# A change to a kernel

A Trainium2 kernel in raw Bass. Each change is traced through the code before it is run; then its result is given, and at the end why.

## The inputs

From the reference program:

~~~python
kernel_name = 'mk_adj_resnorm_d2_adj_r2_0d8848'
_drawn_inputs = setup_inputs
def setup_inputs(seed: int=0):
    np.random.seed(seed)
    _w = jnp.asarray
    def _rec_inputs():
        import jax
        import jax.numpy as jnp
        _gk = jax.random.key(seed)
        x = -0.0005207 + 1.001 * jax.random.normal(jax.random.fold_in(_gk, 1), (4096, 128), jnp.float32)
        _a = jax.random.bernoulli(jax.random.fold_in(_gk, 2), 0.00195312, (4096, 4096))
        _a = jnp.logical_or(_a, jnp.swapaxes(_a, -1, -2))
        _a = jnp.logical_or(_a, jnp.eye(4096, dtype=bool))
        _af = _a.astype(jnp.float32)
        _af = _af * jax.random.uniform(jax.random.fold_in(_gk, 3), (4096, 4096), jnp.float32, 0.05, 5.41998)
        adj = _af
        return (x, adj)
    x, adj = _rec_inputs()
    def _L0_gnn_setup():
        import jax, jax.numpy as jnp
        import numpy as np
        N = 4096
        C = 128
        key = jax.random.key(seed)
        k1, k2, k3 = jax.random.split(key, 3)
        x = jax.random.normal(k1, (N, C), dtype=jnp.float32)
        evals = jax.random.uniform(k2, (N,), dtype=jnp.float32)
        evecs = jax.random.normal(k3, (N, N), dtype=jnp.float32)
        t = jnp.ones((1,), dtype=jnp.float32)
        return {'x': x, 'evals': evals, 'evecs': evecs, 't': t}
    _L0_gnn_all = _L0_gnn_setup()
    _L0_gnn_in = {k: v for k, v in _L0_gnn_all.items() if k in ('evals', 't')}
    del _L0_gnn_all
    def _L1_gnn_setup():
        import jax, jax.numpy as jnp
        import numpy as np
        N = 4096
        F_IN = 128
        F_OUT = 128
        key = jax.random.key(seed)
        k1, k2, k3, k4 = jax.random.split(key, 4)
        x = jax.random.normal(k1, (N, F_IN), dtype=jnp.float32)
        adj = jax.random.uniform(k2, (N, N), dtype=jnp.float32)
        bound = 1.0 / np.sqrt(F_IN)
        W = jax.random.uniform(k3, (F_OUT, F_IN), minval=-bound, maxval=bound, dtype=jnp.float32)
        b = jax.random.uniform(k4, (F_OUT,), minval=-bound, maxval=bound, dtype=jnp.float32)
        return {'x': x, 'adj': adj, 'W': W, 'b': b}
    _L1_gnn_all = _L1_gnn_setup()
    _L1_gnn_in = {k: v for k, v in _L1_gnn_all.items() if k in ('W', 'b')}
    del _L1_gnn_all
    return {'x': x, 'adj': adj, 'L0_gnn_evals': _L0_gnn_in['evals'], 'L0_gnn_t': _L0_gnn_in['t'], 'L1_gnn_W': _L1_gnn_in['W'], 'L1_gnn_b': _L1_gnn_in['b']}
def setup_inputs(seed=0):
    import zlib
    import numpy as np
    out = dict(_drawn_inputs(seed))
    spreads = {}
    factors = {}
    for name, (base, spread) in spreads.items():
        noise = np.random.default_rng([zlib.crc32(name.encode()), seed]).standard_normal(out[name].shape)
        drawn = base * np.exp(spread * noise) if base else spread * noise
        out[name] = jnp.asarray(drawn.astype(out[name].dtype))
    for name, factor in factors.items():
        out[name] = (out[name] * factor).astype(out[name].dtype)
    return out
~~~

## The kernel

This version passes the check below.

~~~python
import concourse.bass as bass
from concourse import mybir
from contextlib import ExitStack
def spectral_gcn_kernel(
    nc: bass.Bass,
    x: bass.AP,
    adj: bass.AP,
    adj_t: bass.AP,
    evals: bass.AP,
    t: bass.AP,
    w_t: bass.AP,
    b: bass.AP,
    out: bass.AP,
):
    fp32 = mybir.dt.float32
    fp32r = mybir.dt.float32r
    ALU = mybir.AluOpType
    ACT = mybir.ActivationFunctionType
    P = nc.NUM_PARTITIONS
    N, C = x.shape
    TILES = N // P
    BANKS = 8
    BANK = N // BANKS
    GROUP = BANK // P
    GROUPS = TILES // GROUP
    RAW = 8
    ROUNDS = TILES // RAW
    HALVES = 2
    HALF = N // HALVES
    HALF_BANKS = BANKS // HALVES
    UNITS = TILES * HALVES
    HIGHS = 4
    LOWS = 2
    STAT = GROUP
    X_AT = 3
    EVAC = 2
    NORMS = 4
    EARLY = 2 * RAW
    TURN_LAG = 2
    SPLITS_AT = (3, 7)
    EPS = 1e-5
    x_v = x.rearrange("(t p) c -> p t c", p=P)
    out_v = out.rearrange("(t p) c -> p t c", p=P)
    ctx = ExitStack()
    with ctx:
        def sb(name, shape, dt=fp32):
            return ctx.enter_context(nc.sbuf_tensor(name, shape, dt))
        def sem(name):
            return ctx.enter_context(nc.semaphore(name))
        raw = [sb(f"raw{s}", [P, N]) for s in range(RAW)]
        high = [sb(f"high{s}", [P, HALF], fp32r) for s in range(HIGHS)]
        low = [sb(f"low{s}", [P, HALF], fp32r) for s in range(LOWS)]
        stat_row = [sb(f"stat_row{s}", [P, C]) for s in range(2)]
        stat_high = [sb(f"stat_high{s}", [P, C], fp32r) for s in range(STAT)]
        stat_low = [sb(f"stat_low{s}", [P, C], fp32r) for s in range(STAT)]
        nodes = sb("nodes", [P, TILES, C])
        evac = [sb(f"evac{s}", [P, BANK]) for s in range(EVAC)]
        identity = sb("identity", [P, P])
        w_t_sb = sb("w_t_sb", [C, C])
        bias_row = sb("bias_row", [P, C])
        evals_sb = sb("evals_sb", [P, TILES])
        t_sb = sb("t_sb", [P, 1])
        t_eff = sb("t_eff", [P, 1])
        decay = sb("decay", [P, TILES])
        coefs = sb("coefs", [P, TILES])
        row_parts = sb("row_parts", [P, TILES, HALVES])
        row_sum = sb("row_sum", [P, TILES])
        row_zero = sb("row_zero", [P, TILES])
        row_safe = sb("row_safe", [P, TILES])
        row_keep = sb("row_keep", [P, TILES])
        row_pow = sb("row_pow", [P, TILES])
        d_inv = sb("d_inv", [P, TILES])
        minus_half = sb("minus_half", [P, TILES])
        stats = sb("stats", [P, NORMS, GROUP, 6])
        moments = sb("moments", [P, NORMS, GROUP, 2])
        minus_mean = sb("minus_mean", [P, NORMS, GROUP])
        var_eps = sb("var_eps", [P, NORMS, GROUP])
        rstd = sb("rstd", [P, NORMS, GROUP])
        shift = sb("shift", [P, NORMS, GROUP])
        psum = [ctx.enter_context(nc.psum_tensor(f"bank{k}", [P, BANK], fp32)) for k in range(BANKS)]
        x_loaded = sem("x_loaded")
        x_rest_loaded = sem("x_rest_loaded")
        x_back = [sem(f"x_back{s}") for s in range(2)]
        small_loaded = sem("small_loaded")
        weights_loaded = sem("weights_loaded")
        raw_loaded = [[sem(f"raw_loaded{s}_{h}") for h in range(HALVES)] for s in range(RAW)]
        high_ready = sem("high_ready")
        low_ready = sem("low_ready")
        stat_ready = sem("stat_ready")
        products_done = sem("products_done")
        constants_ready = sem("constants_ready")
        decay_step = sem("decay_step")
        coefs_ready = sem("coefs_ready")
        bank_done = sem("bank_done")
        evacuated = sem("evacuated")
        turned = sem("turned")
        bank_read = sem("bank_read")
        row_step = sem("row_step")
        row_pow_ready = sem("row_pow_ready")
        d_inv_ready = sem("d_inv_ready")
        norm_step = sem("norm_step")
        var_ready = sem("var_ready")
        rstd_ready = sem("rstd_ready")
        normed = sem("normed")
        bias_added = sem("bias_added")
        result_ready = sem("result_ready")
        stored = sem("stored")
        block = ctx.enter_context(nc.Block())
        def first_tile(pas):
            return RAW if pas == 1 else 0
        def turn_order(pas):
            first = first_tile(pas + 1) // GROUP
            return [first] + [k for k in range(BANKS) if k != first]
        def tiles_of(k):
            return slice(k * GROUP, (k + 1) * GROUP)
        def loop(engine, start, end, tiles, body):
            with engine.Fori(start, end) as i:
                for m in range(tiles):
                    body(i, m, i * tiles + m)
        def peeled(start, end, tiles, body):
            for j in range(start, end):
                body(j // tiles, j % tiles, j)
        @block.sync
        def _(sp):
            def load(source, pas, m, j, row):
                for h in range(HALVES):
                    if not (pas == 0 and isinstance(j, int)):
                        sp.wait_ge(low_ready, (j + (pas * TILES - RAW)) * HALVES + h + 1)
                    cols = slice(h * HALF, (h + 1) * HALF)
                    sp.dma_start(raw[m][:, cols], source[bass.ds(row, P), cols]).then_inc(raw_loaded[m][h], 16)
            sp.dma_start(nodes[:, tiles_of(0), :], x_v[:, tiles_of(0), :]).then_inc(x_loaded, 16)
            peeled(0, X_AT, RAW, lambda i, m, j: load(adj, 0, m, j, j * P))
            sp.dma_start(nodes[:, GROUP:TILES, :], x_v[:, GROUP:TILES, :]).then_inc(x_rest_loaded, 16)
            peeled(X_AT, RAW, RAW, lambda i, m, j: load(adj, 0, m, j, j * P))
            loop(sp, 1, ROUNDS, RAW, lambda i, m, j: load(adj, 0, m, j, j * P))
            loop(sp, 0, ROUNDS - 1, RAW, lambda i, m, j: load(adj_t, 1, m, j, (j + RAW) * P))
            for m in range(RAW):
                load(adj_t, 1, m, TILES - RAW + m, m * P)
            sp.wait_ge(stat_ready, 2 * TILES)
            retained = slice(0, RAW)
            sp.dma_start(nodes[:, retained, :], x_v[:, retained, :]).then_inc(x_back[0], 16)
            sp.dma_start(nodes[:, RAW:TILES, :], x_v[:, RAW:TILES, :]).then_inc(x_back[1], 16)
            loop(sp, 1, ROUNDS, RAW, lambda i, m, j: load(adj_t, 2, m, j, j * P))
            for k in range(BANKS):
                sp.wait_ge(result_ready, k + 1)
                sp.dma_start(out_v[:, tiles_of(k), :], nodes[:, tiles_of(k), :]).then_inc(stored, 16)
            sp.wait_ge(stored, 16 * BANKS)
        @block.scalar
        def _(act):
            act.dma_start(evals_sb[:, :], evals).then_inc(small_loaded, 16)
            act.dma_start(t_sb[:, :], t.partition_broadcast(P)).then_inc(small_loaded, 16)
            act.dma_start(w_t_sb[:, :], w_t).then_inc(weights_loaded, 16)
            act.dma_start(bias_row[:, :], b.partition_broadcast(P)).then_inc(weights_loaded, 16)
            act.wait_ge(decay_step, 2)
            act.activation(coefs[:, :], decay[:, :], ACT.Exp).then_inc(coefs_ready, 1)
            def split_high(pas, i, m, j, halves=range(HALVES)):
                very_first = pas == 0 and isinstance(j, int)
                filled = (1, 1 + ROUNDS, 2 * ROUNDS)[pas] + i
                for h in halves:
                    act.wait_ge(raw_loaded[m][h], 16 * filled)
                    slot = (m * HALVES + h) % HIGHS
                    u = (j + pas * TILES) * HALVES + h
                    if not (very_first and u < HIGHS):
                        act.wait_ge(products_done, u - (HIGHS - 1))
                    piece = raw[m][:, h * HALF:(h + 1) * HALF]
                    if pas == 0:
                        act.activation(high[slot][:, :], piece, ACT.Copy,
                                       accum_out=row_parts[:, bass.ds(j, 1), h]).then_inc(high_ready, 1)
                    else:
                        act.activation(high[slot][:, :], piece, ACT.Copy).then_inc(high_ready, 1)
            def evacuate(pas):
                for n, k in enumerate(turn_order(pas)):
                    c = pas * BANKS + n
                    h, behind = divmod(n, HALF_BANKS)
                    if behind == HALF_BANKS - 1:
                        act.wait_ge(products_done, (pas + 1) * UNITS - HALVES + h + 1)
                    else:
                        act.wait_ge(bank_done, (pas * HALVES + h) * (HALF_BANKS - 1) + behind + 1)
                    if c >= EVAC:
                        act.wait_ge(turned, c - EVAC + 1)
                    act.activation(evac[c % EVAC][:, :], psum[k][:, :], ACT.Copy).then_inc(evacuated, 1)
            def normalise(c, k):
                act.wait_ge(rstd_ready, c + 1)
                for m in range(GROUP):
                    rows = nodes[:, k * GROUP + m, :]
                    last = act.activation(rows, rows, ACT.Identity, bias=shift[:, c % NORMS, m:m + 1],
                                          scale=rstd[:, c % NORMS, m:m + 1])
                return last
            peeled(0, RAW, RAW, lambda i, m, j: split_high(0, i, m, j))
            loop(act, 1, ROUNDS, RAW, lambda i, m, j: split_high(0, i, m, j))
            split_high(1, 0, 0, 0, halves=[0])
            evacuate(0)
            split_high(1, 0, 0, 0, halves=[1])
            peeled(1, RAW, RAW, lambda i, m, j: split_high(1, i, m, j))
            loop(act, 1, ROUNDS, RAW, lambda i, m, j: split_high(1, i, m, j))
            split_high(2, 0, 0, 0, halves=[0])
            evacuate(1)
            split_high(2, 0, 0, 0, halves=[1])
            for j in range(1, EARLY):
                split_high(2, j // RAW, j % RAW, j)
                k, rest = divmod(j, 2)
                if rest == 0 and k < BANKS:
                    normalise(k, k).then_inc(normed, 1)
            loop(act, EARLY // RAW, ROUNDS, RAW, lambda i, m, j: split_high(2, i, m, j))
            evacuate(2)
            for k in range(BANKS):
                normalise(BANKS + k, k).then_inc(result_ready, 1)
        @block.tensor
        def _(pe):
            def product(k, stationary, part, start=False, stop=False):
                cols = slice((k % HALF_BANKS) * BANK, (k % HALF_BANKS + 1) * BANK)
                return pe.matmul(psum[k][:, :], stationary[:, :], part[:, cols], start=start, stop=stop)
            def products(pas, m, j, first=False):
                pe.wait_ge(stat_ready, j + (pas * TILES + 1))
                for h in range(HALVES):
                    u = (j + pas * TILES) * HALVES + h
                    high_slot, low_slot = (m * HALVES + h) % HIGHS, (m * HALVES + h) % LOWS
                    banks = range(h * HALF_BANKS, (h + 1) * HALF_BANKS)
                    if first and pas:
                        pe.wait_ge(bank_read, (pas - 1) * BANKS + (h + 1) * HALF_BANKS)
                    pe.wait_ge(high_ready, u + 1)
                    for k in banks:
                        product(k, stat_low[m], high[high_slot], start=first)
                    for k in banks:
                        product(k, stat_high[m], high[high_slot])
                    pe.wait_ge(low_ready, u + 1)
                    for k in banks:
                        mm = product(k, stat_high[m], low[low_slot])
                    mm.then_inc(products_done, 1)
            def turn(pas, n):
                k, c = turn_order(pas)[n], pas * BANKS + n
                pe.wait_ge(evacuated, c + 1)
                for m in range(GROUP):
                    cols = slice(m * P, (m + 1) * P)
                    if pas < 2:
                        mm = pe.transpose(psum[k][:, cols], evac[c % EVAC][:, cols], identity[:, :])
                    else:
                        mm = pe.matmul(psum[k][:, cols], evac[c % EVAC][:, cols], w_t_sb[:, :],
                                       start=True, stop=True)
                mm.then_inc(turned, 1)
            def last_products(pas):
                m = GROUP - 1
                pe.wait_ge(stat_ready, (pas + 1) * TILES)
                for n, k in enumerate(turn_order(pas)):
                    h = n // HALF_BANKS
                    high_slot, low_slot = (m * HALVES + h) % HIGHS, (m * HALVES + h) % LOWS
                    u = (pas + 1) * UNITS - HALVES + h
                    if n % HALF_BANKS == 0:
                        pe.wait_ge(high_ready, u + 1)
                    product(k, stat_low[m], high[high_slot])
                    product(k, stat_high[m], high[high_slot])
                    if n % HALF_BANKS == 0:
                        pe.wait_ge(low_ready, u + 1)
                    mm = product(k, stat_high[m], low[low_slot], stop=True)
                    mm.then_inc(products_done if n % HALF_BANKS == HALF_BANKS - 1 else bank_done, 1)
                    if n >= TURN_LAG:
                        turn(pas, n - TURN_LAG)
                for n in range(BANKS - TURN_LAG, BANKS):
                    turn(pas, n)
            pe.wait_ge(constants_ready, 3)
            for pas in range(3):
                if pas == 2:
                    pe.wait_ge(weights_loaded, 32)
                peeled(0, GROUP, GROUP, lambda i, m, j: products(pas, m, j, first=(j == 0)))
                loop(pe, 1, GROUPS - 1, GROUP, lambda i, m, j: products(pas, m, j))
                peeled(TILES - GROUP, TILES - 1, GROUP, lambda i, m, j: products(pas, m, j))
                last_products(pas)
        @block.gpsimd
        def _(pool):
            pool.memset(minus_half[:, :], -0.5).then_inc(constants_ready, 1)
            pool.memset(identity[:, :], 0.0).then_inc(constants_ready, 1)
            pool.wait_ge(constants_ready, 2)
            pool.affine_select(out=identity[:, :], in_=identity[:, :], compare_op=ALU.not_equal, fill=1.0,
                               base=0, pattern=[[-1, P]], channel_multiplier=1)\
                .then_inc(constants_ready, 1)
            def split_stationary(pas, m, j):
                q = j + pas * TILES
                tile = j + first_tile(pas)
                if isinstance(tile, int):
                    tile %= TILES
                rows = nodes[:, bass.ds(tile, 1), :]
                flat = rows.rearrange("p a c -> p (a c)")
                pool.wait_ge(x_loaded, 16)
                if not (isinstance(j, int) and q < STAT):
                    pool.wait_ge(products_done, (q - (STAT - 1)) * HALVES)
                if pas == 2:
                    pool.tensor_tensor(stat_row[m % 2][:, :].unsqueeze(1), rows,
                                       d_inv[:, bass.ds(tile, 1)].unsqueeze(2).broadcast_to([P, 1, C]), ALU.mult)
                    pool.drain()
                    flat = stat_row[m % 2][:, :]
                pool.tensor_copy(stat_high[m][:, :], flat)
                pool.drain()
                pool.tensor_tensor(stat_low[m][:, :], flat, stat_high[m][:, :].bitcast(fp32), ALU.subtract)\
                    .then_inc(stat_ready, 1)
            def rstds(c):
                n = c % NORMS
                pool.wait_ge(var_ready, c + 1)
                if c - NORMS >= BANKS:
                    pool.wait_ge(result_ready, c - NORMS - BANKS + 1)
                elif c >= NORMS:
                    pool.wait_ge(normed, c - NORMS + 1)
                pool.tensor_scalar(minus_mean[:, n, :], moments[:, n, :, 0], -1.0, None, ALU.mult)
                pool.tensor_scalar(var_eps[:, n, :], moments[:, n, :, 1], EPS, None, ALU.add)
                pool.drain()
                pool.tensor_tensor(rstd[:, n, :], var_eps[:, n, :], minus_half[:, 0:GROUP], ALU.pow)
                pool.drain()
                pool.tensor_tensor(shift[:, n, :], minus_mean[:, n, :], rstd[:, n, :], ALU.mult)\
                    .then_inc(rstd_ready, 1)
            def add_bias(group):
                pool.drain()
                rows = nodes[:, bass.ds(group * GROUP, GROUP), :]
                pool.tensor_tensor(rows, rows, bias_row[:, :].unsqueeze(1).broadcast_to([P, GROUP, C]), ALU.add)\
                    .then_inc(bias_added, 1)
            pool.wait_ge(x_loaded, 16)
            peeled(0, GROUP, GROUP, lambda i, m, j: split_stationary(0, m, j))
            pool.wait_ge(x_rest_loaded, 16)
            loop(pool, 1, GROUPS, GROUP, lambda i, m, j: split_stationary(0, m, j))
            pool.wait_ge(bank_read, 1)
            peeled(0, GROUP, GROUP, lambda i, m, j: split_stationary(1, m, j))
            pool.wait_ge(bank_read, BANKS)
            loop(pool, 1, GROUPS - RAW // GROUP, GROUP, lambda i, m, j: split_stationary(1, m, j))
            pool.wait_ge(row_step, 4)
            pool.tensor_tensor(row_pow[:, :], row_safe[:, :], minus_half[:, :], ALU.pow).then_inc(row_pow_ready, 1)
            peeled(TILES - RAW, TILES, GROUP, lambda i, m, j: split_stationary(1, m, j))
            pool.wait_ge(d_inv_ready, 1)
            rstds(0)
            for j in range(EARLY):
                if j % GROUP == 0:
                    pool.wait_ge(normed, j // GROUP + 1)
                split_stationary(2, j % GROUP, j)
                k, rest = divmod(j, 2)
                if rest and k < BANKS and k:
                    rstds(k)
                if j % GROUP == GROUP - 1:
                    if j < GROUP:
                        pool.wait_ge(weights_loaded, 32)
                    add_bias(j // GROUP)
            pool.wait_ge(normed, BANKS)
            with pool.Fori(EARLY // GROUP, GROUPS) as i:
                for m in range(GROUP):
                    split_stationary(2, m, i * GROUP + m)
                add_bias(i)
            for k in range(BANKS):
                rstds(BANKS + k)
        @block.vector
        def _(dve):
            dve.wait_ge(small_loaded, 32)
            dve.tensor_scalar(t_eff[:, :], t_sb[:, :], 1e-8, -1.0, ALU.max, ALU.mult).then_inc(decay_step, 1)
            dve.wait_ge(decay_step, 1)
            dve.tensor_scalar(decay[:, :], evals_sb[:, :], t_eff[:, 0:1], None, ALU.mult).then_inc(decay_step, 1)
            def split_low(pas, m, j, h):
                u = (j + pas * TILES) * HALVES + h
                high_slot, low_slot = (m * HALVES + h) % HIGHS, (m * HALVES + h) % LOWS
                dve.wait_ge(high_ready, u + 1)
                if not (isinstance(j, int) and u < LOWS):
                    dve.wait_ge(products_done, u - (LOWS - 1))
                dve.tensor_tensor(low[low_slot][:, :], raw[m][:, h * HALF:(h + 1) * HALF],
                                  high[high_slot][:, :].bitcast(fp32), ALU.subtract).then_inc(low_ready, 1)
            def split_tile(pas, m, j):
                for h in range(HALVES):
                    split_low(pas, m, j, h)
            steps = [0]
            def step_done(instruction):
                instruction.then_inc(norm_step, 1)
                steps[0] += 1
                dve.wait_ge(norm_step, steps[0])
            def row_stats(c, rows):
                s = c % NORMS
                if c >= NORMS:
                    dve.wait_ge(rstd_ready, c - NORMS + 1)
                for m in range(GROUP):
                    last = dve.bn_stats(stats[:, s, m, :], rows[:, m, :])
                step_done(last)
                for m in range(GROUP):
                    last = dve.bn_aggr(moments[:, s, m, :], stats[:, s, m, :])
                last.then_inc(var_ready, 1)
            def bank(k):
                return psum[k][:, :].rearrange("p (m c) -> p m c", m=GROUP)
            def node_rows(k):
                return nodes[:, tiles_of(k), :]
            peeled(0, RAW, RAW, lambda i, m, j: split_tile(0, m, j))
            loop(dve, 1, ROUNDS, RAW, lambda i, m, j: split_tile(0, m, j))
            dve.wait_ge(coefs_ready, 1)
            dve.wait_ge(stat_ready, TILES)
            for n, k in enumerate(turn_order(0)):
                dve.wait_ge(turned, n + 1)
                dve.tensor_tensor(node_rows(k), bank(k),
                                  coefs[:, tiles_of(k)].unsqueeze(2).broadcast_to([P, GROUP, C]), ALU.mult)\
                    .then_inc(bank_read, 1)
                if n in SPLITS_AT:
                    split_low(1, 0, 0, SPLITS_AT.index(n))
            peeled(1, RAW, RAW, lambda i, m, j: split_tile(1, m, j))
            dve.tensor_tensor(row_sum[:, :], row_parts[:, :, 0], row_parts[:, :, 1], ALU.add).then_inc(row_step, 1)
            dve.wait_ge(row_step, 1)
            dve.tensor_scalar(row_zero[:, :], row_sum[:, :], 0.0, None, ALU.is_equal).then_inc(row_step, 1)
            dve.tensor_scalar(row_keep[:, :], row_sum[:, :], 0.0, None, ALU.not_equal).then_inc(row_step, 1)
            dve.wait_ge(row_step, 3)
            dve.tensor_tensor(row_safe[:, :], row_sum[:, :], row_zero[:, :], ALU.add).then_inc(row_step, 1)
            loop(dve, 1, ROUNDS, RAW, lambda i, m, j: split_tile(1, m, j))
            dve.wait_ge(row_pow_ready, 1)
            dve.tensor_tensor(d_inv[:, :], row_pow[:, :], row_keep[:, :], ALU.mult).then_inc(d_inv_ready, 1)
            dve.wait_ge(x_back[0], 16)
            for n, k in enumerate(turn_order(1)):
                if n == RAW // GROUP:
                    dve.wait_ge(x_back[1], 16)
                dve.wait_ge(turned, BANKS + n + 1)
                dve.tensor_tensor(node_rows(k), bank(k), node_rows(k), ALU.add).then_inc(bank_read, 1)
                if n == 0:
                    dve.wait_ge(bank_read, BANKS + 1)
                    row_stats(0, node_rows(0))
                if n == 2:
                    dve.wait_ge(rstd_ready, 1)
                    for m in range(GROUP):
                        last = dve.tensor_scalar(nodes[:, m, :], nodes[:, m, :], rstd[:, 0, m:m + 1],
                                                 shift[:, 0, m:m + 1], ALU.mult, ALU.add)
                    last.then_inc(normed, 1)
                if n in SPLITS_AT:
                    split_low(2, 0, 0, SPLITS_AT.index(n))
            dve.wait_ge(bank_read, 2 * BANKS)
            for j in range(1, EARLY):
                split_low(2, j % RAW, j, 0)
                k, rest = divmod(j + 1, 2)
                if rest == 0 and k < BANKS:
                    row_stats(k, node_rows(k))
                split_low(2, j % RAW, j, 1)
            loop(dve, EARLY // RAW, ROUNDS, RAW, lambda i, m, j: split_tile(2, m, j))
            dve.wait_ge(bias_added, BANKS)
            for k in range(BANKS):
                dve.wait_ge(turned, 2 * BANKS + k + 1)
                for m in range(GROUP):
                    tile = k * GROUP + m
                    last = dve.scalar_tensor_tensor(out=nodes[:, tile, :], in0=bank(k)[:, m, :],
                                                    scalar=d_inv[:, tile:tile + 1], in1=nodes[:, tile, :],
                                                    op0=ALU.mult, op1=ALU.add)
                step_done(last)
                row_stats(BANKS + k, node_rows(k))
def kernel(**inputs):
    import numpy as _np
    import concourse.bacc as _bacc
    from concourse import mybir as _mybir
    from concourse.bass_utils import run_bass_kernel_spmd as _run
    x, adj = _np.asarray(inputs["x"]), _np.asarray(inputs["adj"])
    n, c = x.shape
    partitions = 128
    laid_out = {
        "x": x,
        "adj": adj,
        "adj_t": adj.T,
        "evals": _np.asarray(inputs["L0_gnn_evals"]).reshape(n // partitions, partitions).T,
        "t": _np.asarray(inputs["L0_gnn_t"]),
        "w_t": _np.asarray(inputs["L1_gnn_W"]).T,
        "b": _np.asarray(inputs["L1_gnn_b"]),
    }
    nc = _bacc.Bacc("TRN2", target_bir_lowering=False, num_devices=1)
    arrays, args = {}, []
    for name, a in laid_out.items():
        a = _np.ascontiguousarray(a)
        arrays[f"in_{name}_dram"] = a
        args.append(nc.dram_tensor(f"in_{name}_dram", a.shape, _mybir.dt.from_np(a.dtype), kind="ExternalInput").ap())
    args.append(nc.dram_tensor("out_0_dram", (n, c), _mybir.dt.float32, kind="ExternalOutput").ap())
    spectral_gcn_kernel(nc, *args)
    r = _run(nc, [arrays], core_ids=[0])
    return r.results[0]["out_0_dram"]
~~~

## The check

Each version is built for the chip and then run in the instruction-level simulator with its race detector on. The run must end, and the outputs must be finite and agree with the reference within bounds. A version can fail by a data race, a semaphore race, a deadlock, NaN or inf, wrong values, a read of memory that it has not written, or a refusal by the build. The simulator fills memory that was never written with NaN and refuses most reads of bytes that still belong to an earlier tile.

## Change 1, to the kernel above

~~~diff
--- before.py
+++ after.py
@@ -37,7 +37,8 @@
     NORMS = 4
     EARLY = 2 * RAW
     TURN_LAG = 2
-    SPLITS_AT = (3, 7)
+    STAT_AT = (3, 5)
+    SPLITS_AT = ((3, 7), (5, 7))
     EPS = 1e-5
     x_v = x.rearrange("(t p) c -> p t c", p=P)
     out_v = out.rearrange("(t p) c -> p t c", p=P)
@@ -50,7 +51,6 @@
         raw = [sb(f"raw{s}", [P, N]) for s in range(RAW)]
         high = [sb(f"high{s}", [P, HALF], fp32r) for s in range(HIGHS)]
         low = [sb(f"low{s}", [P, HALF], fp32r) for s in range(LOWS)]
-        stat_row = [sb(f"stat_row{s}", [P, C]) for s in range(2)]
         stat_high = [sb(f"stat_high{s}", [P, C], fp32r) for s in range(STAT)]
         stat_low = [sb(f"stat_low{s}", [P, C], fp32r) for s in range(STAT)]
         nodes = sb("nodes", [P, TILES, C])
@@ -86,6 +86,7 @@
         raw_loaded = [[sem(f"raw_loaded{s}_{h}") for h in range(HALVES)] for s in range(RAW)]
         high_ready = sem("high_ready")
         low_ready = sem("low_ready")
+        stat_high_ready = sem("stat_high_ready")
         stat_ready = sem("stat_ready")
         products_done = sem("products_done")
         constants_ready = sem("constants_ready")
@@ -113,6 +114,11 @@
             return [first] + [k for k in range(BANKS) if k != first]
         def tiles_of(k):
             return slice(k * GROUP, (k + 1) * GROUP)
+        def stationary_rows(pas, j):
+            tile = j + first_tile(pas)
+            if isinstance(tile, int):
+                tile %= TILES
+            return nodes[:, bass.ds(tile, 1), :].rearrange("p a c -> p (a c)"), tile
         def loop(engine, start, end, tiles, body):
             with engine.Fori(start, end) as i:
                 for m in range(tiles):
@@ -168,6 +174,17 @@
                                        accum_out=row_parts[:, bass.ds(j, 1), h]).then_inc(high_ready, 1)
                     else:
                         act.activation(high[slot][:, :], piece, ACT.Copy).then_inc(high_ready, 1)
+            def stat_high_part(pas, m, j):
+                rows, tile = stationary_rows(pas, j)
+                act.wait_ge(x_loaded, 16)
+                if not (pas == 0 and isinstance(j, int) and j < STAT):
+                    act.wait_ge(products_done, (j + (pas * TILES - STAT + 1)) * HALVES)
+                scale = d_inv[:, bass.ds(tile, 1)] if pas == 2 else 1.0
+                act.activation(stat_high[m % STAT][:, :], rows, ACT.Copy, scale=scale)\
+                    .then_inc(stat_high_ready, 1)
+            def split_tile(pas, i, m, j):
+                stat_high_part(pas, m, j)
+                split_high(pas, i, m, j)
             def evacuate(pas):
                 for n, k in enumerate(turn_order(pas)):
                     c = pas * BANKS + n
@@ -179,6 +196,9 @@
                     if c >= EVAC:
                         act.wait_ge(turned, c - EVAC + 1)
                     act.activation(evac[c % EVAC][:, :], psum[k][:, :], ACT.Copy).then_inc(evacuated, 1)
+                    if pas < 2 and n == STAT_AT[pas]:
+                        act.wait_ge(*((bank_read, 1), (normed, 1))[pas])
+                        stat_high_part(pas + 1, 0, 0)
             def normalise(c, k):
                 act.wait_ge(rstd_ready, c + 1)
                 for m in range(GROUP):
@@ -186,22 +206,30 @@
                     last = act.activation(rows, rows, ACT.Identity, bias=shift[:, c % NORMS, m:m + 1],
                                           scale=rstd[:, c % NORMS, m:m + 1])
                 return last
-            peeled(0, RAW, RAW, lambda i, m, j: split_high(0, i, m, j))
-            loop(act, 1, ROUNDS, RAW, lambda i, m, j: split_high(0, i, m, j))
+            act.wait_ge(x_loaded, 16)
+            peeled(0, GROUP, RAW, lambda i, m, j: split_tile(0, i, m, j))
+            act.wait_ge(x_rest_loaded, 16)
+            peeled(GROUP, RAW, RAW, lambda i, m, j: split_tile(0, i, m, j))
+            loop(act, 1, ROUNDS, RAW, lambda i, m, j: split_tile(0, i, m, j))
             split_high(1, 0, 0, 0, halves=[0])
             evacuate(0)
             split_high(1, 0, 0, 0, halves=[1])
-            peeled(1, RAW, RAW, lambda i, m, j: split_high(1, i, m, j))
-            loop(act, 1, ROUNDS, RAW, lambda i, m, j: split_high(1, i, m, j))
+            act.wait_ge(bank_read, BANKS)
+            peeled(1, RAW, RAW, lambda i, m, j: split_tile(1, i, m, j))
+            loop(act, 1, ROUNDS - 1, RAW, lambda i, m, j: split_tile(1, i, m, j))
+            peeled(TILES - RAW, TILES, RAW, lambda i, m, j: split_tile(1, i, m, j))
             split_high(2, 0, 0, 0, halves=[0])
+            act.wait_ge(d_inv_ready, 1)
             evacuate(1)
             split_high(2, 0, 0, 0, halves=[1])
             for j in range(1, EARLY):
-                split_high(2, j // RAW, j % RAW, j)
+                act.wait_ge(normed, j // GROUP + 1)
+                split_tile(2, j // RAW, j % RAW, j)
                 k, rest = divmod(j, 2)
                 if rest == 0 and k < BANKS:
                     normalise(k, k).then_inc(normed, 1)
-            loop(act, EARLY // RAW, ROUNDS, RAW, lambda i, m, j: split_high(2, i, m, j))
+            act.wait_ge(normed, BANKS)
+            loop(act, EARLY // RAW, ROUNDS, RAW, lambda i, m, j: split_tile(2, i, m, j))
             evacuate(2)
             for k in range(BANKS):
                 normalise(BANKS + k, k).then_inc(result_ready, 1)
@@ -273,25 +301,6 @@
             pool.affine_select(out=identity[:, :], in_=identity[:, :], compare_op=ALU.not_equal, fill=1.0,
                                base=0, pattern=[[-1, P]], channel_multiplier=1)\
                 .then_inc(constants_ready, 1)
-            def split_stationary(pas, m, j):
-                q = j + pas * TILES
-                tile = j + first_tile(pas)
-                if isinstance(tile, int):
-                    tile %= TILES
-                rows = nodes[:, bass.ds(tile, 1), :]
-                flat = rows.rearrange("p a c -> p (a c)")
-                pool.wait_ge(x_loaded, 16)
-                if not (isinstance(j, int) and q < STAT):
-                    pool.wait_ge(products_done, (q - (STAT - 1)) * HALVES)
-                if pas == 2:
-                    pool.tensor_tensor(stat_row[m % 2][:, :].unsqueeze(1), rows,
-                                       d_inv[:, bass.ds(tile, 1)].unsqueeze(2).broadcast_to([P, 1, C]), ALU.mult)
-                    pool.drain()
-                    flat = stat_row[m % 2][:, :]
-                pool.tensor_copy(stat_high[m][:, :], flat)
-                pool.drain()
-                pool.tensor_tensor(stat_low[m][:, :], flat, stat_high[m][:, :].bitcast(fp32), ALU.subtract)\
-                    .then_inc(stat_ready, 1)
             def rstds(c):
                 n = c % NORMS
                 pool.wait_ge(var_ready, c + 1)
@@ -306,42 +315,10 @@
                 pool.drain()
                 pool.tensor_tensor(shift[:, n, :], minus_mean[:, n, :], rstd[:, n, :], ALU.mult)\
                     .then_inc(rstd_ready, 1)
-            def add_bias(group):
-                pool.drain()
-                rows = nodes[:, bass.ds(group * GROUP, GROUP), :]
-                pool.tensor_tensor(rows, rows, bias_row[:, :].unsqueeze(1).broadcast_to([P, GROUP, C]), ALU.add)\
-                    .then_inc(bias_added, 1)
-            pool.wait_ge(x_loaded, 16)
-            peeled(0, GROUP, GROUP, lambda i, m, j: split_stationary(0, m, j))
-            pool.wait_ge(x_rest_loaded, 16)
-            loop(pool, 1, GROUPS, GROUP, lambda i, m, j: split_stationary(0, m, j))
-            pool.wait_ge(bank_read, 1)
-            peeled(0, GROUP, GROUP, lambda i, m, j: split_stationary(1, m, j))
-            pool.wait_ge(bank_read, BANKS)
-            loop(pool, 1, GROUPS - RAW // GROUP, GROUP, lambda i, m, j: split_stationary(1, m, j))
             pool.wait_ge(row_step, 4)
             pool.tensor_tensor(row_pow[:, :], row_safe[:, :], minus_half[:, :], ALU.pow).then_inc(row_pow_ready, 1)
-            peeled(TILES - RAW, TILES, GROUP, lambda i, m, j: split_stationary(1, m, j))
-            pool.wait_ge(d_inv_ready, 1)
-            rstds(0)
-            for j in range(EARLY):
-                if j % GROUP == 0:
-                    pool.wait_ge(normed, j // GROUP + 1)
-                split_stationary(2, j % GROUP, j)
-                k, rest = divmod(j, 2)
-                if rest and k < BANKS and k:
-                    rstds(k)
-                if j % GROUP == GROUP - 1:
-                    if j < GROUP:
-                        pool.wait_ge(weights_loaded, 32)
-                    add_bias(j // GROUP)
-            pool.wait_ge(normed, BANKS)
-            with pool.Fori(EARLY // GROUP, GROUPS) as i:
-                for m in range(GROUP):
-                    split_stationary(2, m, i * GROUP + m)
-                add_bias(i)
-            for k in range(BANKS):
-                rstds(BANKS + k)
+            for c in range(2 * BANKS):
+                rstds(c)
         @block.vector
         def _(dve):
             dve.wait_ge(small_loaded, 32)
@@ -356,7 +333,19 @@
                     dve.wait_ge(products_done, u - (LOWS - 1))
                 dve.tensor_tensor(low[low_slot][:, :], raw[m][:, h * HALF:(h + 1) * HALF],
                                   high[high_slot][:, :].bitcast(fp32), ALU.subtract).then_inc(low_ready, 1)
+            def stat_low_part(pas, m, j):
+                rows, tile = stationary_rows(pas, j)
+                high_part = stat_high[m % STAT][:, :].bitcast(fp32)
+                dve.wait_ge(stat_high_ready, j + (pas * TILES + 1))
+                if pas == 2:
+                    low_part = dve.scalar_tensor_tensor(out=stat_low[m % STAT][:, :], in0=rows,
+                                                        scalar=d_inv[:, bass.ds(tile, 1)], in1=high_part,
+                                                        op0=ALU.mult, op1=ALU.subtract)
+                else:
+                    low_part = dve.tensor_tensor(stat_low[m % STAT][:, :], rows, high_part, ALU.subtract)
+                low_part.then_inc(stat_ready, 1)
             def split_tile(pas, m, j):
+                stat_low_part(pas, m, j)
                 for h in range(HALVES):
                     split_low(pas, m, j, h)
             steps = [0]
@@ -387,8 +376,10 @@
                 dve.tensor_tensor(node_rows(k), bank(k),
                                   coefs[:, tiles_of(k)].unsqueeze(2).broadcast_to([P, GROUP, C]), ALU.mult)\
                     .then_inc(bank_read, 1)
-                if n in SPLITS_AT:
-                    split_low(1, 0, 0, SPLITS_AT.index(n))
+                if n == STAT_AT[0]:
+                    stat_low_part(1, 0, 0)
+                if n in SPLITS_AT[0]:
+                    split_low(1, 0, 0, SPLITS_AT[0].index(n))
             peeled(1, RAW, RAW, lambda i, m, j: split_tile(1, m, j))
             dve.tensor_tensor(row_sum[:, :], row_parts[:, :, 0], row_parts[:, :, 1], ALU.add).then_inc(row_step, 1)
             dve.wait_ge(row_step, 1)
@@ -396,7 +387,8 @@
             dve.tensor_scalar(row_keep[:, :], row_sum[:, :], 0.0, None, ALU.not_equal).then_inc(row_step, 1)
             dve.wait_ge(row_step, 3)
             dve.tensor_tensor(row_safe[:, :], row_sum[:, :], row_zero[:, :], ALU.add).then_inc(row_step, 1)
-            loop(dve, 1, ROUNDS, RAW, lambda i, m, j: split_tile(1, m, j))
+            loop(dve, 1, ROUNDS - 1, RAW, lambda i, m, j: split_tile(1, m, j))
+            peeled(TILES - RAW, TILES, RAW, lambda i, m, j: split_tile(1, m, j))
             dve.wait_ge(row_pow_ready, 1)
             dve.tensor_tensor(d_inv[:, :], row_pow[:, :], row_keep[:, :], ALU.mult).then_inc(d_inv_ready, 1)
             dve.wait_ge(x_back[0], 16)
@@ -414,16 +406,27 @@
                         last = dve.tensor_scalar(nodes[:, m, :], nodes[:, m, :], rstd[:, 0, m:m + 1],
                                                  shift[:, 0, m:m + 1], ALU.mult, ALU.add)
                     last.then_inc(normed, 1)
-                if n in SPLITS_AT:
-                    split_low(2, 0, 0, SPLITS_AT.index(n))
+                if n == STAT_AT[1]:
+                    stat_low_part(2, 0, 0)
+                if n in SPLITS_AT[1]:
+                    split_low(2, 0, 0, SPLITS_AT[1].index(n))
             dve.wait_ge(bank_read, 2 * BANKS)
             for j in range(1, EARLY):
+                stat_low_part(2, j % RAW, j)
                 split_low(2, j % RAW, j, 0)
                 k, rest = divmod(j + 1, 2)
                 if rest == 0 and k < BANKS:
                     row_stats(k, node_rows(k))
                 split_low(2, j % RAW, j, 1)
-            loop(dve, EARLY // RAW, ROUNDS, RAW, lambda i, m, j: split_tile(2, m, j))
+            dve.wait_ge(weights_loaded, 32)
+            with dve.Fori(EARLY // RAW, ROUNDS) as i:
+                for m in range(RAW):
+                    split_tile(2, m, i * RAW + m)
+                    if m % 2:
+                        group = (i - EARLY // RAW) * GROUP + m // 2
+                        rows = nodes[:, bass.ds(group * GROUP, GROUP), :]
+                        dve.tensor_tensor(rows, rows, bias_row[:, :].unsqueeze(1).broadcast_to([P, GROUP, C]),
+                                          ALU.add).then_inc(bias_added, 1)
             dve.wait_ge(bias_added, BANKS)
             for k in range(BANKS):
                 dve.wait_ge(turned, 2 * BANKS + k + 1)
~~~

### Trace

1. The diff in order.
- Constants: `STAT_AT = (3, 5)`, and `SPLITS_AT` gets one pair per pass.
- `stat_row` goes; semaphore `stat_high_ready` comes.
- `stationary_rows` returns a row view of `nodes` and a tile index.
- Scalar queue: `stat_high_part` writes `stat_high[m % STAT]`. It is called in every tile and once inside `evacuate`, and new waits on `x_loaded`, `x_rest_loaded`, `bank_read`, `d_inv_ready` and `normed` appear.
- Gpsimd: `split_stationary` and `add_bias` go; what remains is constants, `row_pow` and `rstds(0..15)`.
- Vector: `stat_low_part` writes `stat_low` and raises `stat_ready`. Pass 1's last round is peeled, and the bias add moves into the last loop.

2. Removed waits. Gpsimd lost its waits on `x_loaded`, `x_rest_loaded`, `bank_read` 1 and 8, `products_done`, `d_inv_ready`, `normed` and `weights_loaded`. The scalar queue now has all of them but the last, which vector takes before its bias loop. `rstds` reads only `moments`, `minus_half` and its own buffers, so it needs none of them beyond its own `normed` and `result_ready` waits.

3. Pass 0, first trips. j=0..3 read tiles 0..3 after `x_loaded` 16, and j=4 comes after `x_rest_loaded` 16. Can that second wait stall the loads? SP issues rows 0..2, then the rest of x, then rows 3..7, with no wait among them. It cannot.
Slots: j=4 writes slot 0 after `products_done` (4-3)*2 = 2, which is tile 0 complete. j=20 waits 34, tile 16 complete; j=31 waits 56, tile 27 complete. Each is the previous user of its slot.

4. `stat_low` has no `products_done` wait of its own. Could vector overwrite a slot that TensorE still reads? `dve.wait_ge(stat_high_ready, j + (pas * TILES + 1))` is met only after the scalar queue passed its `products_done` wait for that slot, and that covers both stationary halves. Vector's earlier read of the same `stat_high` slot is covered too: TensorE waits for `stat_ready` of that tile before the products counted. Slot indices agree: m runs 0..7 here with `% STAT`, and TensorE uses j % 4.

5. First turnover. The scalar queue evacuates n=0..3; n=3 waits `products_done` 63 and `turned` 2. Then it waits for `bank_read` 1, which is vector's write of group 2, since `turn_order(0)` begins with 2. Vector needs `turned` 1 (TensorE at n=2), `coefs_ready`, and `stat_ready` 32, raised by vector itself after tile 31. Met.
`stat_high_part(1, 0, 0)` reads tile 8, in group 2, and writes slot 0 after `products_done` 58, tile 28 complete. `last_products` uses slot 3 only.

6. Vector at n=3 waits `turned` 4, issued after TensorE's n=5, which needs `evacuated` 4. That evacuation precedes the new scalar instruction. Vector then waits `stat_high_ready` 33, which needs `bank_read` 1, already raised. Its split waits `high_ready` 65, done before `evacuate`, and `products_done` 63. At n=7 it needs `high_ready` 66, raised straight after `evacuate(0)`. No cycle here.

7. Pass 1. The scalar queue waits `bank_read` 8, raised at vector's n=7 before that trip's split, so this ends. j=1..7 use tiles 9..15; the loop j=8..23 uses 16..31; the peeled j=24..31 gives 32..39 mod 32 = 0..7. Both engines peel alike, and `filled` for i=3 is 8, the fourth load of that pass. Vector's reads of its own group results are ordered through `bank_read`, the scalar queue and `stat_high_ready`.

8. Does x returning overwrite live rows? SP waits `stat_ready` 64. That is raised by vector's last low part of pass 1, which itself follows every scalar read of `nodes` in that pass. Closed.

9. `d_inv`. The scalar queue waits `d_inv_ready` before `evacuate(1)`. Vector makes it after its pass 1 tiles and `row_pow_ready`; gpsimd needs only `row_step` 4 for that. None of these depends on `evacuate(1)`.

10. Second turnover. At n=5 the scalar queue waits `normed` 1. Vector gives it at n=2, needing `turned` 11 (TensorE at n=4, `evacuated` 11) and `rstd_ready` 1, from `rstds(0)`, fed by vector's n=0. All these evacuations are earlier. `stat_high_part(2, 0, 0)` reads normalised tile 0 and writes slot 0 after 122. Vector at n=5 waits `turned` 14, needing `evacuated` 14, which is the evacuation just before the new instruction. Then 65 on `stat_high_ready`, and its split needs 129. All are met.

11. EARLY loop, scalar side: j=4 needs `normed` 2, from vector's one and `normalise(1)` at j=2. j=8 needs 3 (j=4), j=12 needs 4 (j=6). After j=14 the count is 8. `normalise(k)` at j=2k needs `row_stats(k)`, at vector's j=2k-1 between its halves, which needs only scalar work of j ≤ 2k-1. `rstds(4)` waits `normed` 1 and `rstds(7)` waits 4. `rstds(8)` waits 5, `rstds(12)` `result_ready` 1. The plain order 0..15 matches the order of `var_ready`.

12. Bias add on vector. In i=2, m=1 gives group 0 after tile 17; in i=3, m=7 gives group 7 after tile 31. Group g holds tiles up to 4g+3, and the add follows tile 17+2g. At g=4 that is 19 against 25; at g=7, 31 against 31. Is the scalar read of tile 31 over? Vector's low part of tile 31 waited `stat_high_ready` 96 in that same trip. Vector's own read is earlier on its FIFO, so only write-after-read remains. `normalise(7)` finished before, since the scalar queue waited `normed` 8. `bias_added` totals 8 and is still waited for before the final stage.

13. Operands. The Trainium skill's ScalarE page allows scale as a `[128,1]` pointer and computes in fp32, so high is the rounded x*d_inv. Vector's product minus that high gives the matching remainder. All operands are in SBUF from partition 0. In the last loop `d_inv[:, bass.ds(tile, 1)]` is a pointer scalar at a register offset on both engines; the Trainium skill does not say whether the builder takes that for a scalar field. `accum_out` already has a register offset, though it is an output. This is a residual risk of refusal, not a found fault.

14. Weighing. No race, cycle or stale count was found. The riskiest access is the bias add into group 7 just after tile 31's reads, closed by `dve.wait_ge(stat_high_ready, j + (pas * TILES + 1))`. The register-offset pointer scalars remain as doubt. The forecast is a pass.

Verdict before the run: it passes the check (chance of passing: 81 in 100).

### Result

The version failed with a data race.

~~~text
RaceCondition: Single-core race (core 0)
WRITE(nodes) without proper synchronization with prior op READ(nodes) which is DVE instruction #384, but this WRITE is only synchronized with DVE instructions through #383.
Prior Instruction I-4575 : DVE TensorScalarPtr out=[dt.float32r@stat_low3_set:[[128, 128], [1, 128]]] in=[dt.float32@nodes_set:R[DVE_tmp_4582][[4096, 128], [1, 128]], dt.float32@d_inv_set:R[DVE_tmp_4586][[32, 128], [1, 1]], dt.float32@stat_high3_set:[[128, 128], [1, 128]]] op0=AluOpType.mult reverse0=False op1=AluOpType.subtract reverse1=False apply_transpose=False is_tensor_scalar_addr=False is_scalar_tensor_tensor=True is_tensor_tensor_scan=False negate_second_output=False  update:S[stat_ready]++1
Current Instruction I-4602 : DVE TensorTensor out=[dt.float32@nodes_set:R[DVE_tmp_4611][[4096, 128], [1, 512]]] in=[dt.float32@nodes_set:R[DVE_tmp_4611][[4096, 128], [1, 512]], dt.float32@bias_row_set:[[128, 128], [0, 4], [1, 128]]] op=AluOpType.add  update:S[bias_added]++1
~~~

## Trying a fix

The message sets Vector's bias add against Vector's own earlier `stat_low3` read of `nodes`. Recounted, 331 Vector instructions precede the last loop; fifteen tiles of three, seven adds and one more make #384: tile 31's low part. The add follows at i=3, m=7 on group 7, rows 28..31. Between them, `split_low` waits at most for `products_done` 190, which proves tile 30's second split, #383. `stat_high_ready` 96 precedes #384 and proves only Scalar's read. Step 12 took queue order as enough for write-after-read; it is not. The change's moved `ALU.add` set this off. The write needs completion of #384: `stat_ready` 96. A wait at the add supplies it for every group; the other group adds touch only tiles already proved read.

~~~diff
--- before.py
+++ after.py
@@ -425,4 +425,5 @@
                     if m % 2:
                         group = (i - EARLY // RAW) * GROUP + m // 2
+                        dve.wait_ge(stat_ready, i * RAW + (m + 2 * TILES + 1))
                         rows = nodes[:, bass.ds(group * GROUP, GROUP), :]
                         dve.tensor_tensor(rows, rows, bias_row[:, :].unsqueeze(1).broadcast_to([P, GROUP, C]),
~~~

At i=3, m=7 the wait asks 24 + 7 + 64 + 1 = 96, the count that tile 31's low part raises. That instruction stands earlier on the same queue, so the wait cannot deadlock, and later raises are issued after it. The register expression has the form of waits already built. What remains is the final stage, not reached before; its waits on `bias_added`, `turned` and `rstd_ready` recount well. A hidden fault there is the main risk, and a small one. Chance of passing: 91 in 100.

The patched version passed the check.

The pass confirms that the read of tile 31 was the missing order and that the final stage is clean in the simulator; the patched version was not run on a chip. The wait cures the fault: the read itself raises the count. It stands before all eight adds, though the last alone needed it, so at the other seven it adds order beyond need.

## Why change 1 failed

The rule that decides: for the checker, a Vector write over bytes that an earlier Vector instruction read, as in this pair, needs that read's completion proved by a wait or a drain, and queue position alone does not count. Before the change both accesses ran on gpsimd, where `pool.drain()` in `split_stationary` and in `add_bias` stood between them.

On a chip, likely no harm (not run). The skill pages give Vector a strict FIFO whose next op normally waits for the pipe, and two 2048-column subtractions lie between. Their measured stale cases are reads after writes, which one intervening op removes. There the pages and the checker differ.

The trace in hindsight. Step 12 reached the very pair, tile 31 against group 7, then let it go: "Vector's own read is earlier on its FIFO, so only write-after-read remains." It assumed that the check accepts queue order for a write after a read. Step 14 then closed the access with `stat_high_ready` 96, which orders only the scalar queue's read.

The printed code showed the need. Step 2 listed the lost waits and none of the three lost `pool.drain()` calls. Vector elsewhere waits on its own semaphores, as in `step_done` and `dve.wait_ge(bank_read, BANKS + 1)`, there before it reads its own writes. Setting `products_done` 190 against 191, the first count that TensorE raises after its wait for `stat_ready` 96, would have exposed the gap.

Step 13's doubt about register-offset pointer scalars is settled for both engines: the patched version keeps them, was built and passed.

To carry over. When work moves to another engine and a `drain` goes with the removed block, find for each write the wait or drain that covers that engine's own last read of those bytes. Work it out at the trip where the index just read falls inside the range written.
